# A change to a kernel

A Trainium2 kernel in raw Bass. Each change is traced through the code before it is run; then its result is given, and at the end why.

## The inputs

From the reference program:

~~~python
kernel_name = 'mk_adaln_ffn_d2_seqx_r8_b6c822'
~~~

The reference program's inputs, by name, type and shape:

~~~text
x: float32 [8, 256, 128]
cond_64: float32 [8, 64]
mask_BxS_bf1: bool [8, 256]
L0_cond_g_norm: float32 [128]
L0_cond_Wq: float32 [128, 1024]
L0_cond_Wkv: float32 [128, 128]
L0_cond_q_scale: float32 [64]
L0_cond_k_scale: float32 [64]
L0_cond_null_attn_bias: float32 [16]
L0_cond_w0: float32 [1, 128]
L0_cond_b0: float32 [128]
L0_cond_g0: float32 [128]
L0_cond_w1: float32 [128, 128]
L0_cond_b1: float32 [128]
L0_cond_g1: float32 [128]
L0_cond_w2: float32 [128, 16]
L0_cond_b2: float32 [16]
L0_cond_Wout: float32 [1024, 128]
L0_cond_g_out: float32 [128]
L0_ffn_Wr: float32 [128, 8]
L0_ffn_rb: float32 [8]
L0_ffn_W1: float32 [8, 128, 256]
L0_ffn_W2: float32 [8, 256, 128]
L0_ffn_W3: float32 [8, 128, 256]
L0_ffn_Ws1: float32 [128, 256]
L0_ffn_Ws2: float32 [256, 128]
L0_ffn_Ws3: float32 [128, 256]
L1_cond_wt: float32 [8, 128]
L1_cond_wg: float32 [8, 64]
L1_cond_w_gate: float32 [8, 128, 64]
L1_cond_w_up: float32 [8, 128, 64]
L1_cond_w_down: float32 [8, 64, 128]
L1_cond_sw_gate: float32 [128, 128]
L1_cond_sw_up: float32 [128, 128]
L1_cond_sw_down: float32 [128, 128]
L1_ffn_attn_mask: bool [512, 512]
L1_ffn_Wg: float32 [128, 16]
L1_ffn_Wq: float32 [16, 128, 64]
L1_ffn_bq: float32 [16, 64]
L1_ffn_Wkv: float32 [16, 128, 128]
L1_ffn_bkv: float32 [16, 128]
L1_ffn_Wo: float32 [16, 64, 128]
L1_ffn_bo: float32 [128]
L1_ffn_ln_g: float32 [128]
L1_ffn_ln_b: float32 [128]
~~~

## The kernel

This version passes the check below. Parts that the changes do not touch are left out, as marked.

~~~python
from contextlib import ExitStack
import concourse.bass as bass
from concourse import mybir
F32 = mybir.dt.float32
F32R = mybir.dt.float32r
BF16 = mybir.dt.bfloat16
I32 = mybir.dt.int32
U8 = mybir.dt.uint8
ALU = mybir.AluOpType
ACT = mybir.ActivationFunctionType
AX = mybir.AxisListType.X
P = 128
B, S, D = 8, 256, 128
T = S // P
HEADS, DH = 16, 64
PAIRS = HEADS // 2
GROUPS = HEADS // 4
E = 8
HID = 256
HC = HID // P
# ... lines 21 to 23 left out
BIG = 1e30
# ... lines 25 to 34 left out
PIECES = 10
PIECES_AT = 8
# ... lines 37 to 44 left out
MATS = [("w1m", D), ("w2m", HEADS), ("wg", E), ("ident", P), ("sel", E // 2 * P)]
NMATS = sum(n for _, n in MATS)
KT = S + 2
# ... lines 48 to 57 stand in the diff
NGU = X0 + 3
QROUNDS = 5
RSQRT_STEPS = 8
PRE_STEPS = 1 + RSQRT_STEPS
NORM_STEPS = 3 + RSQRT_STEPS
ROUTE_STEPS = 8
def offsets(parts):
    at, out = 0, {}
# ... lines 66 to 72 left out
def piece_at(b, h):
    at = b * HEADS + h - PIECES_AT if isinstance(b, int) else PIECES
    return at if 0 <= at < PIECES else None
# ... lines 76 to 81 left out
def m_use(name, b, has):
    return m_first(b) + m_order(has).index(name)
def d_use(name, m):
    return m * ND + D_ALL.index(name)
def each_reversed(ap):
    return bass.AP(ap.tensor, ap.offset + P - 1, [list(ap.ap[0]), [P, 4], [-1, P]])
def wait(eng, sem, value):
    if isinstance(value, int) and value <= 0:
        return
    eng.wait_ge(sem, value)
class Steps:
    def __init__(self, eng, sem, per):
        self.eng, self.sem, self.per = eng, sem, per
    def start(self, b):
        self.b, self.k = b, 0
    def link(self, ins):
        self.k += 1
        ins.then_inc(self.sem, 1)
        self.eng.wait_ge(self.sem, self.b * self.per + self.k)
    def end(self):
        assert self.k == self.per, (self.k, self.per)
def build(nc, x_in, mask_in, split_in, down_in, rows_in, krows_in, cols_in, mats_in, rel_dram, out):
    with ExitStack() as ctx:
        def sb(name, shape, dt=F32):
            return ctx.enter_context(nc.sbuf_tensor(name, shape, dt))
        def sem(name):
            return ctx.enter_context(nc.semaphore(name))
        def bank(name):
            return ctx.enter_context(nc.psum_tensor(name, [P, 512], F32))
        bank_s = [bank("bank_s0"), bank("bank_s1")]
        bank_pt = bank("bank_pt")
        bank_pv = bank("bank_pv")
        bank_m = bank("bank_m")
# ... lines 115 to 117 left out
        krows, cols, mats = sb("krows", [P, NKROWS]), sb("cols", [P, len(COLS)]), sb("mats", [P, NMATS])
        x_sb = sb("x_sb", [P, B * T, D])
# ... lines 120 to 126 stand in the diff
        kscale = sb("kscale", [P, 1])
        cond_logit = sb("cond_logit", [P, B * E])
        null_out = sb("null_out", [P, D])
        xn = sb("xn", [P, T, D])
        xnT_hi, xnT_lo = sb("xnT_hi", [P, S], F32R), sb("xnT_lo", [P, S], F32R)
        q_raw = sb("q_raw", [P, T, HEADS * DH])
# ... lines 133 to 150 stand in the diff
        act_g, gated = sb("act_g", [P, 512]), sb("gated", [P, 512])
        hid = sb("hid", [P, X1 * S])
        acc = sb("acc", [P, T, D])
        lg, chosen, top8, ldiff, w_tok = (sb(n, [P, T, E]) for n in ("lg", "chosen", "top8", "ldiff", "w_tok"))
        cand, cand_left = sb("cand", [P, T, 2 * E]), sb("cand_left", [P, T, 2 * E])
        lsum = sb("lsum", [P, T])
# ... lines 157 to 163 stand in the diff
        cond_rep = later[0:DH, HEAD:HEAD + B * P].rearrange("p (b n) -> p b n", b=B)
        stage = [hid[:, 0:PIECE], hid[:, PIECE:2 * PIECE]]
# ... lines 166 to 172 stand in the diff
        def hi(name, a=0, n=None):
            at, size = so[name]
            return w_hi[:, at + a:at + a + (size if n is None else n)]
        def lo(name, a=0, n=None):
            at, size = so[name]
# ... lines 178 to 188 left out
        ident = mat("ident")
# ... lines 190 to 193 left out
        rel_stored, out_stored = sem("rel_stored"), sem("out_stored")
        bias_loaded = [sem(f"bias_loaded{g}") for g in range(GROUPS)]
        hi_split, lo_split = sem("hi_split"), sem("lo_split")
        head_hi, head_lo = sem("head_hi"), sem("head_lo")
        net_pe, net_act, net_dve, rel_ready = sem("net_pe"), sem("net_act"), sem("net_dve"), sem("rel_ready")
        set_pe, set_dve = sem("set_pe"), sem("set_dve")
        steps_pre, steps_norm, steps_route, steps_last = (sem(n) for n in ("steps_pre", "steps_norm", "steps_route", "steps_last"))
        sum_ready = sem("sum_ready")
# ... lines 202 to 208 stand in the diff
        yn_ready = sem("yn_ready")
        g_full, act_ready, g_read = sem("g_full"), sem("act_ready"), sem("g_read")
        u_full, u_read = sem("u_full"), sem("u_read")
        diff_ready, tanh_ready, w_ready = sem("diff_ready"), sem("tanh_ready"), sem("w_ready")
        resid_ready, norm_ready, out_ready = sem("resid_ready"), sem("norm_ready"), sem("out_ready")
# ... lines 214 to 217 left out
        KT_ZEROED, NK_READY, NK_COLUMNS, NV_COPIED, COND_COPIED0, COND_COPIED1, LOGIT, SET = range(1, 9)
        @block.sync
        def _(sp):
# ... lines 221 to 236 left out
            for c in range(PIECES):
                if c >= 2:
                    sp.wait_ge(lo_split, c - 1)
                a, b = piece(c)
                sp.dma_start(stage[c % 2][:, 0:b - a], split_in[:, a:b]).then_inc(ld_piece[c], 16)
# ... lines 242 to 248 stand in the diff
        @block.tensor
        def _(pe):
            def split3(dst, a_hi, a_lo, b_hi, b_lo):
                nc.tensor.matmul(dst, a_hi, b_hi, start=True, stop=False)
                nc.tensor.matmul(dst, a_lo, b_hi, start=False, stop=False)
# ... lines 254 to 277 stand in the diff
                wait(pe, pt_copied, n)
                p = prob[:, h % 4, :]
                nc.tensor.transpose(bank_pt[:, 0:P], p[:, SB0:SB0 + P], ident)
                nc.tensor.transpose(bank_pt[:, P:2 * P], p[:, SB1:SB1 + P], ident)
                nc.tensor.transpose(bank_pt[:, 2 * P:3 * P], p[:, SB1 + P:SB1 + 2 * P], ident).then_inc(pt_full, 1)
            def values(h, b):
                n = b * HEADS + h
                pe.wait_ge(pt_copied, n + 1)
                if h == 0:
                    pe.wait_ge(val_ready, b + 1)
                if h % 4 == 0:
                    wait(pe, on_ready, b * GROUPS + h // 4)
                pt, o = probT[:, h % 2, :], (h % 4) * DH
                out0 = bank_pv[:, o:o + DH]
                out1 = bank_pv[:, 4 * DH + o:4 * DH + o + DH]
                nc.tensor.matmul(out0, pt[:, 0:P], val[:, 0, :], start=True, stop=True)
                nc.tensor.matmul(out1, pt[:, P:2 * P], val[:, 0, :], start=True, stop=False)
                nc.tensor.matmul(out1, pt[:, 2 * P:3 * P], val[:, 1, :], start=False, stop=True).then_inc(pv_done, 1)
# ... lines 296 to 310 left out
            def x_transposes(b, has):
                take_m("XT", b, has)
                pe.wait_ge(xn_ready, b + 2)
                for t in range(T):
                    mm = nc.tensor.transpose(bank_m[:, t * P:(t + 1) * P], xn[:, t, :], ident)
                mm.then_inc(m_full, 1)
# ... lines 317 to 327 left out
            def k_transposes(b, has):
                take_m("KT", b, has)
                pe.wait_ge(kn_ready, b + 2)
                for t in range(T):
                    mm = nc.tensor.transpose(bank_m[:, t * P:(t + 1) * P], kn[:, t, :], ident)
                mm.then_inc(m_full, 1)
# ... lines 334 to 375 left out
            def weight_rows(r, m):
                take_d(f"WB{r}", m)
                for j in range(2):
                    mm = nc.tensor.matmul(bank_d[:, j * S:(j + 1) * S], sel[:, (2 * r + j) * P:(2 * r + j + 1) * P],
                                          wT[:], start=True, stop=True)
                mm.then_inc(d_full, 1)
            def layer1_down(m):
                take_d("DOWN", m)
                for t in range(T):
                    for j in range(X1):
                        mm = nc.tensor.matmul(bank_d[:, t * D:(t + 1) * D], hid[:, j * S + t * P:j * S + (t + 1) * P],
                                              dn("wd", j), start=(j == 0), stop=(j == X1 - 1))
                mm.then_inc(d_full, 1)
            def turn(b, has):
# ... lines 390 to 406 stand in the diff
                        pe.wait_ge(lo_split, PIECES)
                    if moe and h == 6:
                        tok_transposes("YT", yn, yn_ready, m)
                    if tail:
                        if h == 0:
                            tok_transposes("X1T", acc, None, m1)
                        if h == 1:
# ... lines 414 to 419 stand in the diff
                        values(HEADS - 1, m)
                    if moe and 6 < h < 6 + X0:
# ... lines 422 to 429 stand in the diff
                        if h == 5:
                            layer1_down(m1)
                    if moe and 7 <= h < 7 + X0:
                        expert_down(h - 7, m)
                    if pre and h in Q_AT:
# ... lines 435 to 446 stand in the diff
            def hidden_transposes(layer):
                pe.wait_ge(net_dve, (HS0, HS1)[layer])
                for t in range(2):
                    mm = nc.tensor.transpose(bank_pt[:, t * P:(t + 1) * P], hs[:, t, :], ident)
                mm.then_inc(net_pe, 1)
            first = parts(-1)
# ... lines 453 to 455 left out
            for t in range(2):
                mm = nc.tensor.matmul(bank_pv[:, t * D:(t + 1) * D], hT[:, t * P:(t + 1) * P], mat("w1m"),
# ... lines 458 to 469 left out
            pe.wait_ge(set_dve, NK_READY)
            nc.tensor.transpose(bank_s[1][:, 0:P], nk_unit, ident).then_inc(set_pe, 1)
            nc.tensor.transpose(bank_s[0][:, 0:P], row("nv"), ident).then_inc(set_pe, 1)
            for half, dst in enumerate((bank_u, bank_g)):
                for i in range(4):
                    b0 = (4 * half + i) * DH
                    mm = nc.tensor.transpose(dst[0:DH, i * P:(i + 1) * P], row("cond")[:, b0:b0 + DH], ident)
# ... lines 477 to 482 stand in the diff
                                      start=True, stop=True)
# ... lines 484 to 490 stand in the diff
            mm.then_inc(set_pe, 1)
            for b in (0, 1):
                if b == 1:
                    pe.wait_ge(set_dve, SET)
# ... lines 495 to 500 left out
        def _(act):
            def split_hi(c):
                act.wait_ge(ld_piece[c], 16)
                a, b = piece(c)
                nc.scalar.activation(w_hi[:, a:b], stage[c % 2][:, 0:b - a], ACT.Copy).then_inc(hi_split, 1)
            def net_tanh(layer):
                act.wait_ge(net_dve, (TANH0_IN, TANH1_IN)[layer])
                nc.scalar.activation(hs, hb, ACT.Tanh, scale=0.5).then_inc(net_act, 1)
# ... lines 509 to 524 stand in the diff
            def copy_x(b, has):
                copy_m("XT", b, has, xnT_hi[:], col("g_norm")).then_inc(m_hi, 1)
            def copy_q_round(r, b, has):
                if r == 0:
                    wait(act, qn_ready, (b + 1) * GROUPS)
                copy_m(f"Q{r}", b, has, q_raw[:, r // 2, r % 2 * 512:(r % 2 + 1) * 512]).then_inc(m_free, 1)
            def copy_kv(b, has):
                wait(act, val_ready, b + 1)
# ... lines 533 to 541 stand in the diff
                p = prob[:, h % 4, :]
                for t, (at, w) in enumerate(((SB0, P + 1), (SB1, S + 1))):
# ... lines 544 to 561 left out
            def copy_hi(name, scale, m):
                act.wait_ge(d_full, d_use(name, m) + 1)
                nc.scalar.activation(yT_hi[:], bank_d[:, 0:S], ACT.Copy, scale=scale).then_inc(d_hi, 1)
            def route_tanh(i, m):
                act.wait_ge(diff_ready, 2 * m + i + 1)
                nc.scalar.activation(ldiff[:], ldiff[:], ACT.Tanh, scale=1.0 if i == 0 else 0.5).then_inc(tanh_ready, 1)
            def turn(b, has):
# ... lines 569 to 574 stand in the diff
                        copy_x(b, has)
                    if pre and h == 12:
# ... lines 577 to 581 left out
                    if tail:
# ... lines 583 to 586 left out
                        if h == 3:
                            act.wait_ge(d_full, d_use("WT", m1) + 1)
                            nc.scalar.activation(wT[:], bank_d[0:E, 0:S], ACT.Copy).then_inc(d_free, 1)
                        if h in (1, 2, 3):
                            gate_act(X0 + h - 1, m1)
                    if moe and 6 < h < 6 + X0:
# ... lines 593 to 622 stand in the diff
            nc.scalar.activation(w_hi[:, 0:HEAD], stage_head, ACT.Copy).then_inc(head_hi, 1)
            copy_x(-1, first)
            copy_q_round(0, -1, first)
            copy_q_round(1, -1, first)
            net_tanh(1)
# ... lines 628 to 636 stand in the diff
                turn(b, parts(b))
            with act.Fori(2, B - 1) as b:
# ... lines 639 to 642 left out
        def _(pool):
            def split_lo(c):
                pool.wait_ge(hi_split, c + 1)
                a, b = piece(c)
                nc.gpsimd.tensor_tensor(w_lo[:, a:b], stage[c % 2][:, 0:b - a], w_hi[:, a:b].bitcast(F32),
                                        ALU.subtract).then_inc(lo_split, 1)
# ... lines 649 to 656 left out
            def square(k, b, has):
# ... lines 658 to 660 left out
                if k < 4:
                    src = q_raw[:, k // 2, k % 2 * 512:(k % 2 + 1) * 512]
                    dst = sq[:, k % 2, :]
                else:
                    src = kv_raw[:, :, 0:DH]
                    dst = sq[:, k % 2, 0:T * DH].rearrange("p (t d) -> p t d", t=T)
                nc.gpsimd.tensor_tensor(dst, src, src, ALU.mult).then_inc(sq_ready, 1)
# ... lines 668 to 684 stand in the diff
                        batch_mask(h, b)
                        if h - 1 in Q_AT:
                            square(Q_AT[h - 1], b, has)
                        if h == 7:
                            square(4, b, has)
                    if has["tail"] and h == 1:
                        pool.wait_ge(d_free, d_use("X1T", b - 2))
# ... lines 692 to 710 stand in the diff
                if h % 4 == 0:
# ... lines 712 to 720 left out
        def _(dve):
            V = nc.vector
            chain = Steps(dve, sem("steps_set"), 0)
# ... lines 724 to 728 left out
            def rsqrt(steps, y, x, tmp):
                rsqrt_begin(steps, y, x, tmp)
                rsqrt_end(steps, y, x, tmp)
            def rsqrt_begin(steps, y, x, tmp):
                steps.link(V.tensor_scalar(y.bitcast(I32), x.bitcast(I32), -0.5, RSQRT_MAGIC, ALU.mult, ALU.add))
                steps.link(V.tensor_tensor(tmp, y, y, ALU.mult))
                steps.link(V.scalar_tensor_tensor(out=tmp, in0=tmp, scalar=-0.5, in1=x, op0=ALU.mult, op1=ALU.mult))
                steps.link(V.scalar_tensor_tensor(out=y, in0=tmp, scalar=1.5, in1=y, op0=ALU.add, op1=ALU.mult))
            def rsqrt_end(steps, y, x, tmp):
                steps.link(V.tensor_tensor(tmp, y, y, ALU.mult))
                steps.link(V.scalar_tensor_tensor(out=tmp, in0=tmp, scalar=HALLEY_A, in1=x, op0=ALU.mult, op1=ALU.mult))
                steps.link(V.scalar_tensor_tensor(out=tmp, in0=tmp, scalar=HALLEY_B, in1=tmp, op0=ALU.add, op1=ALU.mult))
                steps.link(V.scalar_tensor_tensor(out=y, in0=tmp, scalar=1.875, in1=y, op0=ALU.add, op1=ALU.mult))
# ... lines 742 to 754 left out
            def normalise_values(g, b):
                dve.wait_ge(pv_done, b * HEADS + 4 * g + 4)
                V.reciprocal(r_sum[:], s_sum[:, :, 4 * g:4 * g + 4]).then_inc(sum_ready, 1)
                dve.wait_ge(sum_ready, b * GROUPS + g + 1)
                V.tensor_tensor(on[:, g % 2].rearrange("p t (h d) -> p t h d", h=4),
                                bank_pv[:].rearrange("p (t h d) -> p t h d", t=T, h=4),
                                r_sum[:, :, :, None].broadcast_to([P, T, 4, DH]), ALU.mult).then_inc(on_ready, 1)
# ... lines 762 to 789 stand in the diff
                    i = V.tensor_scalar(xn[:, t, :], x_sb[:, n, :], x_mv[:, n, 0:1], x_rstd[:, bass.ds(n, 1)],
                                        ALU.subtract, ALU.mult)
# ... lines 792 to 796 left out
            def sum_squares(k, b):
                dve.wait_ge(sq_ready, (b + 1) * QROUNDS + k + 1)
                if k < 4:
                    dst, n = ss[:, k * E:(k + 1) * E], 512
                else:
                    dst, n = ss[:, T * HEADS:T * HEADS + T], T * DH
# ... lines 803 to 809 left out
            def normalise_k(b):
                rsqrt_end(pre_steps, rn[:], ss[:], rn_tmp[:])
                pre_steps.end()
                for t in range(T):
                    i = V.tensor_scalar(kn[:, t, :].rearrange("p (c d) -> p c d", c=2),
# ... lines 815 to 820 stand in the diff
                                ALU.subtract).then_inc(val_ready, 1)
            def token_low(name, i, scale, m):
                dve.wait_ge(d_hi, 2 * m + i + 1)
                V.scalar_tensor_tensor(out=yT_lo[:], in0=bank_d[:, 0:S], scalar=scale, in1=yT_hi[:].bitcast(F32),
                                       op0=ALU.mult, op1=ALU.subtract).then_inc(d_free, 1)
            def route(i, m):
# ... lines 827 to 830 left out
                src = bank_d[:, 0:T * E].rearrange("p (t e) -> p t e", t=T)
# ... lines 832 to 899 left out
            def last_stats(m):
                last_steps.start(m)
                dve.wait_ge(d_free, d_use("DOWN", m) + 1)
                for t in range(T):
                    stat = V.bn_stats(o_stat[:, t, :], norm[:, t, :])
                last_steps.link(stat)
                carry_wait(HEADS + 1)
                for t in range(T):
# ... lines 908 to 915 stand in the diff
                                        ALU.subtract, ALU.mult)
                last_steps.link(i)
# ... lines 918 to 920 left out
            def turn(b, has):
                att, pre, moe, tail = (has[n] for n in ("att", "pre", "moe", "tail"))
                m, m1 = b - 1, b - 2
                for h in range(HEADS):
# ... lines 925 to 930 left out
                    if moe and h == 3:
# ... lines 932 to 937 stand in the diff
                        if h in (1, 2, 3):
                            gate_up(X0 + h - 1, m1)
                    if moe and 6 < h < 6 + X0:
                        gate_up(h - 6, m)
                    ahead = h + LEAD
# ... lines 943 to 950 left out
                    if tail:
                        if h == 1:
                            route(1, m1)
                        if h == 2:
                            route_weights(1, m1)
# ... lines 956 to 963 stand in the diff
                            add_expert(h - 7, m)
                    if pre:
# ... lines 966 to 977 left out
                    if tail:
# ... lines 979 to 986 stand in the diff
                if layer == 0:
# ... lines 988 to 995 left out
                for t in range(2):
                    stat = V.bn_stats(y_stat[:, t, :], hb[:, t, :])
# ... lines 998 to 1033 left out
            def null_key():
# ... lines 1035 to 1037 left out
                V.tensor_scalar(kscale[:], kscale[:], -SCALE_QK, None, ALU.mult)
                chain.link(V.tensor_reduce(v, nk_sq[:, 0:DH], AX, ALU.add))
# ... lines 1040 to 1046 stand in the diff
            dve.wait_ge(net_pe, HW2)
# ... lines 1048 to 1058 stand in the diff
            for k in range(1, QROUNDS):
                sum_squares(k, -1)
# ... lines 1061 to 1069 stand in the diff
            for half, src in enumerate((bank_u, bank_g)):
                dve.wait_ge(set_pe, COND_T0 + half)
                V.tensor_copy(cond_rep[:, 4 * half:4 * half + 4, :],
                              src[0:DH, :].rearrange("p (b n) -> p b n", b=4)).then_inc(set_dve, 1)
# ... lines 1074 to 1128 left out
~~~

## The check

Each version is built for the chip and then run in the instruction-level simulator with its race detector on. The run must end, and the outputs must be finite and agree with the reference within bounds. A version can fail by a data race, a semaphore race, a deadlock, NaN or inf, wrong values, a read of memory that it has not written, or a refusal by the build. The simulator fills memory that was never written with NaN and refuses most reads of bytes that still belong to an earlier tile. The race detector takes semaphore waits and drains, with what follows from them, as order. Queue order serves between TensorE's matmuls and transposes, except in the row-tile case below; on another engine it does not order a compute instruction's write after an earlier compute instruction's read, whatever the distance. It also counts as data races, when nothing orders them, two engines on one PSUM bank and 32-partition quadrant, reads included; two matmuls from different row tiles of one tiling mode into one bank and quadrant; and two Pool instructions in which different Q7 cores both read or both write the same 16 partitions, the cores being counted from each operand's start partition. A wait on an engine's compute instruction covers its earlier compute instructions. Most reads of SBUF or PSUM bytes last written under another tensor's name are refused, padding included.

## Change 1, to the kernel above

~~~diff
--- before.py
+++ after.py
@@ -48,10 +48,12 @@
 SB1, SB0 = 0, KT
 SW = KT + P + 2
 REL = S + P
-M_ALL = [("QT1", "att"), ("XT", "pre"), ("Q0", "pre"), ("OT3", "moe"), ("Q1", "pre"), ("WO", "moe"), ("Q2", "pre"),
-         ("QT2", "att"), ("Q3", "pre"), ("KV", "pre"), ("OT0", "att"), ("QT3", "att"), ("OT1", "att"),
-         ("QT0", "pre"), ("KT", "pre"), ("OT2", "att")]
+M_ALL = [("QP2", "att"), ("QP3", "att"), ("XT", "pre"), ("Q0", "pre"), ("OT3", "moe"), ("Q1", "pre"), ("WO", "moe"),
+         ("Q2", "pre"), ("QP4", "att"), ("QP5", "att"), ("Q3", "pre"), ("KV", "pre"), ("OT0", "att"), ("QP6", "att"),
+         ("QP7", "att"), ("OT1", "att"), ("QP0", "pre"), ("KT", "pre"), ("QP1", "pre"), ("OT2", "att")]
 Q_AT = {1: 0, 2: 1, 3: 2, 5: 3}
+PAIRS_AT = {0: 3, 4: 4, 5: 5, 8: 6, 9: 7}
+FIRST_PAIRS_AT = {11: 0, 13: 1}
 LEAD = 3
 D_ALL = ["YT", "LOG0"] + [f"D{e}" for e in range(X0)] + ["X1T", "LOG1", "WT", "WB0", "WB1", "DOWN"]
 ND = len(D_ALL)
@@ -120,7 +122,6 @@
         bias_all = sb("bias_all", [P, HEADS, S + 1])
         bias_b = sb("bias_b", [P, HEADS, SW])
         mask_u8 = sb("mask_u8", [P, B, S], U8)
-        mask_add = sb("mask_add", [P, B, SW], BF16)
         mask_row, idle = sb("mask_row", [P, SW]), sb("idle", [P, HEADS + 2])
         x_stat, x_mv = sb("x_stat", [P, B * T, 6]), sb("x_mv", [P, B * T, 2])
         x_var, x_rstd, x_tmp = sb("x_var", [P, B * T]), sb("x_rstd", [P, B * T]), sb("x_tmp", [P, B * T])
@@ -133,18 +134,18 @@
         kv_raw = sb("kv_raw", [P, T, 2 * DH])
         sq = sb("sq", [P, 2, 512])
         ss, rn, rn_tmp = sb("ss", [P, T * HEADS + T]), sb("rn", [P, T * HEADS + T]), sb("rn_tmp", [P, T * HEADS + T])
-        qn = sb("qn", [P, T, HEADS * DH])
+        qn = sb("qn", [P, T, HEADS, 2 * DH])
         kn = sb("kn", [P, T, P])
         val = sb("val", [P, T, DH])
-        kT = sb("kT", [P, SW])
-        qT = sb("qT", [P, 2, 2, S])
+        kT_hi, kT_lo = sb("kT_hi", [P, SW], F32R), sb("kT_lo", [P, SW], F32R)
+        qT = sb("qT", [P, 2, 2, S], F32R)
         prob = sb("prob", [P, 4, SW])
         s_min, s_sum = sb("s_min", [P, 4, T]), sb("s_sum", [P, T, HEADS])
         probT = sb("probT", [P, 2, 3 * P])
         r_sum = sb("r_sum", [P, T, 4])
         on = sb("on", [P, 2, T, 4 * DH])
         oT = sb("oT", [P, PAIRS, S])
-        y_raw, yn = sb("y_raw", [P, T, D]), sb("yn", [P, T, D])
+        yn = sb("yn", [P, T, D])
         y_stat, y_mv, y_var = sb("y_stat", [P, T, 6]), sb("y_mv", [P, T, 2]), sb("y_var", [P, T])
         y_rstd, y_tmp = sb("y_rstd", [P, T]), sb("y_tmp", [P, T])
         yT_hi, yT_lo = sb("yT_hi", [P, S], F32R), sb("yT_lo", [P, S], F32R)
@@ -157,7 +158,7 @@
         wT = sb("wT", [E, S])
         o_stat, o_mv, o_var = sb("o_stat", [P, T, 6]), sb("o_mv", [P, T, 2]), sb("o_var", [P, T])
         o_rstd, o_tmp = sb("o_rstd", [P, T]), sb("o_tmp", [P, T])
-        norm, resid, out_sb = sb("norm", [P, T, D]), sb("resid", [P, T, D]), sb("out_sb", [P, T, D])
+        norm, resid = sb("norm", [P, T, D]), sb("resid", [P, T, D])
         rows = oT[:].rearrange("p a s -> p (a s)")[:, 0:NROWS]
         later = bias_b[:].rearrange("p h w -> p (h w)")
         stage_head = later[:, 0:HEAD]
@@ -166,7 +167,7 @@
         hb, hs = (act_g[:, i * 2 * D:(i + 1) * 2 * D].rearrange("p (t d) -> p t d", t=2) for i in range(2))
         hT = gated[:, 0:2 * D]
         rel = prob[0:HEADS, 3, 0:REL]
-        nv_rep, nk_sq, nk_unit = yn[:, 0, :], y_raw[:, 0, :], y_raw[:, 1, :]
+        nv_rep, nk_sq, nk_unit = yn[:, 0, :], acc[:, 0, :], acc[:, 1, :]
         so, do, ro, ko, mo = offsets(SPLIT), offsets(DOWN), offsets(ROWS), offsets(KROWS), offsets(MATS)
         def piece(c):
             return HEAD + c * PIECE, min(HEAD + (c + 1) * PIECE, NSPLIT)
@@ -202,7 +203,8 @@
         m_full, m_free, m_hi = sem("m_full"), sem("m_free"), sem("m_hi")
         d_full, d_free, d_hi = sem("d_full"), sem("d_free"), sem("d_hi")
         xn_ready, sq_ready, ss_ready = sem("xn_ready"), sem("sq_ready"), sem("ss_ready")
-        qn_ready, kn_ready, val_ready = sem("qn_ready"), sem("kn_ready"), sem("val_ready")
+        qm_ready, qh_ready, qn_ready = sem("qm_ready"), sem("qh_ready"), sem("qn_ready")
+        kn_ready, val_ready, k_hi = sem("kn_ready"), sem("val_ready"), sem("k_hi")
         batch_bias, mask_ready = sem("batch_bias"), sem("mask_ready")
         s_full, s_read, p_ready = sem("s_full"), sem("s_read"), sem("p_ready")
         pt_full, pt_copied, pv_done, on_ready = sem("pt_full"), sem("pt_copied"), sem("pv_done"), sem("on_ready")
@@ -242,7 +244,7 @@
             out_v = out.rearrange("b (t p) d -> b p t d", p=P)
             def store(m):
                 sp.wait_ge(out_ready, m + 1)
-                sp.dma_start(out_v[m], out_sb[:]).then_inc(out_stored, 16)
+                sp.dma_start(out_v[m], norm[:]).then_inc(out_stored, 16)
             for m in range(B):
                 store(m)
             sp.wait_ge(out_stored, 16 * B)
@@ -254,24 +256,24 @@
                 return nc.tensor.matmul(dst, a_hi, b_lo, start=False, stop=True)
             def take_m(name, b, has):
                 wait(pe, m_free, m_use(name, b, has))
-            def q_transposes(g, bq, b, has):
-                take_m(f"QT{g}", b, has)
-                pe.wait_ge(qn_ready, bq * GROUPS + g + 1)
+            def q_transposes(p, bq, b, has):
+                take_m(f"QP{p}", b, has)
+                pe.wait_ge(qn_ready, bq * GROUPS + p // 2 + 1)
                 for j in range(2):
                     for t in range(T):
-                        c = (2 * g + j) * P
-                        mm = nc.tensor.transpose(bank_m[:, (j * T + t) * P:(j * T + t + 1) * P], qn[:, t, c:c + P], ident)
+                        mm = nc.tensor.transpose(bank_m[:, (j * T + t) * P:(j * T + t + 1) * P], qn[:, t, 2 * p + j, :],
+                                                 ident)
                 mm.then_inc(m_full, 1)
             def scores(h, bq, use=None):
-                g, j, o = h // 4, h % 4 // 2, DH * (h % 2)
                 if use is not None:
                     pe.wait_ge(m_free, use + 1)
                 wait(pe, s_read, bq * HEADS + h - 1)
-                q = qT[o:o + DH, g % 2, j, :]
-                dst = bank_s[h % 2]
-                nc.tensor.matmul(dst[:, SB0:SB0 + P + 1], q[:, 0:P], kT[o:o + DH, SB0:SB0 + P + 1], start=True, stop=True)
-                nc.tensor.matmul(dst[:, SB1:SB1 + S + 1], q[:, P:2 * P], kT[o:o + DH, SB1:SB1 + S + 1],
-                                 start=True, stop=True).then_inc(s_full, 1)
+                q = qT[:, h // 2 % 2, h % 2, :]
+                for t, (at, w) in enumerate(((SB0, P + 2), (SB1, S + 2))):
+                    dst = bank_s[h % 2][:, at:at + w]
+                    nc.tensor.matmul(dst, q[:, t * P:(t + 1) * P], kT_hi[:, at:at + w], start=True, stop=False)
+                    mm = nc.tensor.matmul(dst, q[:, t * P:(t + 1) * P], kT_lo[:, at:at + w], start=False, stop=True)
+                mm.then_inc(s_full, 1)
             def p_transposes(h, b):
                 n = b * HEADS + h
                 pe.wait_ge(p_ready, n + 1)
@@ -390,17 +392,18 @@
                 att, pre, moe, tail = (has[n] for n in ("att", "pre", "moe", "tail"))
                 m, m1 = b - 1, b - 2
                 for h in range(HEADS):
+                    if att and h == 0:
+                        q_transposes(2, b, b, has)
+                    ahead = h + LEAD
+                    if att and ahead < HEADS:
+                        scores(ahead, b, m_use(f"QP{ahead // 2}", b, has) if ahead % 2 == 0 else None)
+                    if pre and ahead >= HEADS:
+                        n = ahead - HEADS
+                        scores(n, b + 1, m_use(("KT", "QP1")[n // 2], b, has) if n % 2 == 0 else None)
                     if moe and h == 2:
                         o_transposes(3, m, b, has)
                     if moe and h == 3:
                         out_projection(b, has)
-                    ahead = h + LEAD
-                    if att and ahead < HEADS:
-                        scores(ahead, b, m_use(f"QT{ahead // 4}", b, has) if ahead % 4 == 0 else None)
-                    if pre and ahead >= HEADS:
-                        scores(ahead - HEADS, b + 1, m_use("KT", b, has) if ahead == HEADS else None)
-                    if pre and h == 1:
-                        x_transposes(b, has)
                     if pre and h == 12:
                         k_transposes(b, has)
                     if isinstance(b, int) and b == 1 and h == 6:
@@ -414,6 +417,9 @@
                             logits("LOG1", "wt", m1)
                         if h == 3:
                             weight_transposes(m1)
+                    if pre and h == 1:
+                        x_transposes(b, has)
+                    if tail:
                         if h in (1, 2, 3):
                             gate_up(X0 + h - 1, m1)
                     if moe and h == 0:
@@ -422,8 +428,10 @@
                         gate_up(h - 6, m)
                     if att:
                         p_transposes(h, b)
-                    if att and h in (0, 4, 8):
-                        q_transposes(h // 4 + 1, b, b, has)
+                    if att and h in PAIRS_AT:
+                        q_transposes(PAIRS_AT[h], b, b, has)
+                    if pre and h in FIRST_PAIRS_AT:
+                        q_transposes(FIRST_PAIRS_AT[h], b + 1, b, has)
                     if tail:
                         if h in (3, 4):
                             weight_rows(h - 3, m1)
@@ -435,12 +443,12 @@
                         q_round(Q_AT[h], b, has)
                     if pre and h == 6:
                         kv_round(b, has)
-                    if pre and h == 11:
-                        q_transposes(0, b + 1, b, has)
+                    if att and h == 6:
+                        values(h - 1, b)
                     if moe and h == 6:
                         logits("LOG0", "wr", m)
                         gate_up(0, m)
-                    if att and h >= 1:
+                    if att and h >= 1 and h != 6:
                         values(h - 1, b)
                     if att and h in (6, 10, 14):
                         o_transposes((h - 6) // 4, b, b, has)
@@ -477,6 +485,7 @@
                 mm.then_inc(set_pe, 1)
             q_transposes(0, 0, -1, first)
             k_transposes(-1, first)
+            q_transposes(1, 0, -1, first)
             pe.wait_ge(set_dve, COND_COPIED1)
             for b in range(B):
                 mm = nc.tensor.matmul(bank_d[:, b * E:(b + 1) * E], cond_rep[:, b, :], mat("wg")[0:DH, :],
@@ -484,7 +493,7 @@
             mm.then_inc(set_pe, 1)
             scores(0, 0, m_use("KT", -1, first))
             scores(1, 0)
-            scores(2, 0)
+            scores(2, 0, m_use("QP1", -1, first))
             pe.wait_ge(ld_down, 16)
             for j in range(PAIRS):
                 mm = nc.tensor.matmul(bank_u[:, 0:D], nv_rep, dn("wout", j), start=(j == 0), stop=(j == PAIRS - 1))
@@ -509,16 +518,20 @@
             def copy_m(name, b, has, dst, scale=None):
                 u = m_use(name, b, has)
                 wait(act, m_full, u + 1)
-                src = each_reversed(bank_m[:]) if name[1] == "T" and name[0] in "QO" else bank_m[:, 0:dst.free_size()]
+                src = each_reversed(bank_m[:]) if name[0:2] in ("QP", "OT") else bank_m[:, 0:dst.free_size()]
                 if scale is None:
                     i = nc.scalar.activation(dst, src, ACT.Copy)
                 else:
                     i = nc.scalar.activation(dst, src, ACT.Copy, scale=scale)
                 return i
-            def copy_q(g, b, has):
-                bq = b + 1 if g == 0 else b
-                wait(act, s_full, bq * HEADS + 4 * g - 4)
-                copy_m(f"QT{g}", b, has, qT[:, g % 2, :, :].rearrange("p j (t s) -> p (j t) s", t=T)).then_inc(m_free, 1)
+            def copy_q(p, bq, b, has):
+                wait(act, s_full, bq * HEADS + 2 * p - 2)
+                copy_m(f"QP{p}", b, has, qT[:, p % 2, :, :].rearrange("p j (t s) -> p (j t) s", t=T)).then_inc(m_free, 1)
+            def q_high(g, b):
+                act.wait_ge(qm_ready, (b + 1) * GROUPS + g + 1)
+                nc.scalar.activation(qn[:, :, 4 * g:4 * g + 4, 0:DH].bitcast(F32R),
+                                     q_raw[:, :, 4 * g * DH:4 * (g + 1) * DH].rearrange("p t (h d) -> p t h d", d=DH),
+                                     ACT.Copy).then_inc(qh_ready, 1)
             def copy_o(g, b, has):
                 copy_m(f"OT{g}", b, has,
                        oT[:, 2 * g:2 * g + 2, :].rearrange("p j (t s) -> p (j t) s", t=T)).then_inc(m_free, 1)
@@ -533,9 +546,9 @@
                 copy_m("KV", b, has, kv_raw[:].rearrange("p t n -> p (t n)")).then_inc(m_free, 1)
             def copy_k(b, has):
                 wait(act, s_full, (b + 1) * HEADS)
-                copy_m("KT", b, has, kT[:, SB1:SB1 + S], kscale[:, 0:1])
-                nc.scalar.activation(kT[:, SB0:SB0 + P], bank_m[:, 0:P], ACT.Copy,
-                                     scale=kscale[:, 0:1]).then_inc(m_free, 1)
+                copy_m("KT", b, has, kT_hi[:, SB1:SB1 + S], kscale[:, 0:1])
+                nc.scalar.activation(kT_hi[:, SB0:SB0 + P], bank_m[:, 0:P], ACT.Copy,
+                                     scale=kscale[:, 0:1]).then_inc(k_hi, 1)
             def exps(h, b):
                 n = b * HEADS + h
                 act.wait_ge(s_read, n + 1)
@@ -569,6 +582,8 @@
                 att, pre, moe, tail = (has[n] for n in ("att", "pre", "moe", "tail"))
                 m, m1 = b - 1, b - 2
                 for h in range(HEADS):
+                    if att and h == 0:
+                        copy_q(2, b, b, has)
                     if moe and h == 2:
                         copy_o(3, b, has)
                     if pre and h == 1:
@@ -593,30 +608,32 @@
                         gate_act(h - 6, m)
                     if att:
                         copy_pt(h, b)
-                    if att and h in (0, 4, 8):
-                        copy_q(h // 4 + 1, b, has)
+                    if att and h in PAIRS_AT:
+                        copy_q(PAIRS_AT[h], b, b, has)
+                    if pre and h in FIRST_PAIRS_AT:
+                        copy_q(FIRST_PAIRS_AT[h], b + 1, b, has)
                     if tail and h == 5:
                         act.wait_ge(d_full, d_use("DOWN", m1) + 1)
-                        wait(act, out_ready, m1)
+                        wait(act, out_stored, 16 * m1)
                         nc.scalar.activation(norm[:].rearrange("p t d -> p (t d)"), bank_d[:, 0:T * D],
                                              ACT.Copy).then_inc(d_free, 1)
                     if pre and h in Q_AT:
                         copy_q_round(Q_AT[h], b, has)
                     if pre and h == 6:
                         copy_kv(b, has)
-                    if pre and h == 11:
-                        copy_q(0, b, has)
                     if moe and h == 6:
                         gate_act(0, m)
                     if att and h in (6, 10, 14):
                         copy_o((h - 6) // 4, b, has)
-                    if piece_at(b, h) is not None:
-                        split_hi(piece_at(b, h))
                     ahead = h + LEAD
                     if att and ahead < HEADS:
                         exps(ahead, b)
                     if pre and ahead >= HEADS:
                         exps(ahead - HEADS, b + 1)
+                    if pre and 10 <= h < 10 + GROUPS:
+                        q_high(h - 10, b)
+                    if piece_at(b, h) is not None:
+                        split_hi(piece_at(b, h))
             first = parts(-1)
             net_tanh(0)
             act.wait_ge(ld_head, 16)
@@ -628,9 +645,14 @@
             copy_q_round(2, -1, first)
             copy_q_round(3, -1, first)
             copy_kv(-1, first)
-            copy_q(0, -1, first)
-            act.wait_ge(set_dve, NK_COLUMNS)
+            act.wait_ge(set_dve, KT_ZEROED)
+            q_high(0, -1)
+            q_high(1, -1)
+            copy_q(0, 0, -1, first)
             copy_k(-1, first)
+            copy_q(1, 0, -1, first)
+            q_high(2, -1)
+            q_high(3, -1)
             for h in range(LEAD):
                 exps(h, 0)
             for b in (0, 1):
@@ -668,17 +690,20 @@
             def normalise_q(g, b, has):
                 if g == 0:
                     pool.wait_ge(steps_pre, (b + 2) * PRE_STEPS)
-                    if has["att"]:
-                        pool.wait_ge(m_full, m_use("QT3", b, has) + 1)
-                c = slice(4 * g * DH, 4 * (g + 1) * DH)
+                q = q_raw[:, :, 4 * g * DH:4 * (g + 1) * DH].rearrange("p t (h d) -> p t h d", d=DH)
                 inverse = rn[:, 0:T * HEADS].rearrange("p (t h) -> p t h", t=T)[:, :, 4 * g:4 * g + 4]
-                nc.gpsimd.tensor_tensor(qn[:, :, c].rearrange("p t (h d) -> p t h d", d=DH),
-                                        q_raw[:, :, c].rearrange("p t (h d) -> p t h d", d=DH),
-                                        inverse[:, :, :, None].broadcast_to([P, T, 4, DH]), ALU.mult).then_inc(qn_ready, 1)
+                nc.gpsimd.tensor_tensor(q, q, inverse[:, :, :, None].broadcast_to([P, T, 4, DH]),
+                                        ALU.mult).then_inc(qm_ready, 1)
+            def q_low(g, b):
+                pool.wait_ge(qh_ready, (b + 1) * GROUPS + g + 1)
+                heads = qn[:, :, 4 * g:4 * g + 4, :]
+                nc.gpsimd.tensor_tensor(heads[:, :, :, DH:2 * DH],
+                                        q_raw[:, :, 4 * g * DH:4 * (g + 1) * DH].rearrange("p t (h d) -> p t h d", d=DH),
+                                        heads[:, :, :, 0:DH], ALU.subtract).then_inc(qn_ready, 1)
             def turn(b, has):
                 for h in range(HEADS):
-                    if piece_at(b, h) is not None:
-                        split_lo(piece_at(b, h))
+                    if has["pre"] and 11 <= h < 11 + GROUPS:
+                        q_low(h - 11, b)
                     if has["pre"] and 10 <= h < 10 + GROUPS:
                         normalise_q(h - 10, b, has)
                     if has["pre"]:
@@ -692,19 +717,23 @@
                         wait(pool, out_ready, b - 2)
                         nc.gpsimd.tensor_tensor(resid[:], acc[:], krow("ln_b")[:, None, :].broadcast_to([P, T, D]),
                                                 ALU.add).then_inc(resid_ready, 1)
-                    if has["tail"] and h == 14:
+                    if has["tail"] and h == 15:
                         pool.wait_ge(norm_ready, b - 1)
                         pool.wait_ge(resid_ready, b - 1)
-                        wait(pool, out_stored, 16 * (b - 2))
-                        nc.gpsimd.tensor_tensor(out_sb[:], norm[:], resid[:], ALU.add).then_inc(out_ready, 1)
+                        nc.gpsimd.tensor_tensor(norm[:], norm[:], resid[:], ALU.add).then_inc(out_ready, 1)
+                    if piece_at(b, h) is not None:
+                        split_lo(piece_at(b, h))
             first = parts(-1)
             pool.wait_ge(head_hi, 1)
             nc.gpsimd.tensor_tensor(w_lo[:, 0:HEAD], stage_head, w_hi[:, 0:HEAD].bitcast(F32),
                                     ALU.subtract).then_inc(head_lo, 1)
             for k in range(QROUNDS):
                 square(k, -1, first)
-            for g in range(GROUPS):
-                normalise_q(g, -1, first)
+            for g in range(GROUPS + 1):
+                if g < GROUPS:
+                    normalise_q(g, -1, first)
+                if g > 0:
+                    q_low(g - 1, -1)
             pool.wait_ge(set_dve, LOGIT)
             pool.wait_ge(head_lo, 1)
             for h in range(HEADS):
@@ -762,28 +791,31 @@
             def take_output(b, has):
                 use = m_use("WO", b, has)
                 dve.wait_ge(m_full, use + 1)
-                V.tensor_tensor(y_raw[:], bank_m[:, 0:T * D].rearrange("p (t d) -> p t d", t=T),
+                V.tensor_tensor(yn[:], bank_m[:, 0:T * D].rearrange("p (t d) -> p t d", t=T),
                                 null_out[:, None, :].broadcast_to([P, T, D]), ALU.add).then_inc(m_free, 1)
-            def output_norm(b, has):
+            def output_stats(b, has):
                 norm_steps.start(b - 1)
                 dve.wait_ge(m_free, m_use("WO", b, has) + 1)
                 for t in range(T):
-                    stat = V.bn_stats(y_stat[:, t, :], y_raw[:, t, :])
+                    stat = V.bn_stats(y_stat[:, t, :], yn[:, t, :])
                 norm_steps.link(stat)
                 carry_wait(HEADS)
                 for t in range(T):
                     stat = V.bn_aggr(y_mv[:, t, :], y_stat[:, t, :])
                 norm_steps.link(stat)
                 norm_steps.link(V.tensor_scalar(y_var[:], y_mv[:, :, 1], LN_EPS, None, ALU.add))
+            def output_scale():
                 rsqrt(norm_steps, y_rstd[:], y_var[:], y_tmp[:])
                 for t in range(T):
-                    i = V.tensor_scalar(yn[:, t, :], y_raw[:, t, :], y_mv[:, t, 0:1], y_rstd[:, t:t + 1],
+                    i = V.tensor_scalar(yn[:, t, :], yn[:, t, :], y_mv[:, t, 0:1], y_rstd[:, t:t + 1],
                                         ALU.subtract, ALU.mult)
                 i.then_inc(yn_ready, 1)
                 norm_steps.end()
             def take_mask(b):
                 wait(dve, batch_bias, (b + 1) * HEADS)
-                V.tensor_scalar(mask_row[:], mask_add[:, b + 1, :], 1.0, None, ALU.mult).then_inc(mask_ready, 1)
+                V.tensor_scalar(mask_row[:, SB1:SB1 + S], mask_u8[:, b + 1, :], -BIG, BIG, ALU.mult, ALU.add)
+                V.tensor_scalar(mask_row[:, SB0:SB0 + P], mask_u8[:, b + 1, 0:P], -BIG, BIG, ALU.mult,
+                                ALU.add).then_inc(mask_ready, 1)
             def normalise_x(b):
                 for t in range(T):
                     n = (b + 1) * T + t
@@ -815,6 +847,14 @@
                                         kv_raw[:, t, None, 0:DH].broadcast_to([P, 2, DH]),
                                         rn[:, T * HEADS + t:T * HEADS + t + 1], None, ALU.mult)
                 i.then_inc(kn_ready, 1)
+            def key_low(at, keys):
+                cs = slice(at, at + keys.free_size())
+                return V.scalar_tensor_tensor(out=kT_lo[0:DH, cs], in0=keys, scalar=kscale[0:DH, 0:1],
+                                              in1=kT_hi[0:DH, cs].bitcast(F32), op0=ALU.mult, op1=ALU.subtract)
+            def k_low(b):
+                dve.wait_ge(k_hi, b + 2)
+                key_low(SB1, bank_m[0:DH, 0:S])
+                key_low(SB0, bank_m[0:DH, 0:P]).then_inc(m_free, 1)
             def shift_values(b):
                 wait(dve, pv_done, b * HEADS)
                 V.tensor_tensor(val[:], kv_raw[:, :, DH:2 * DH], krow("nv_row")[:, None, :].broadcast_to([P, T, DH]),
@@ -908,8 +948,6 @@
                     stat = V.bn_aggr(o_mv[:, t, :], o_stat[:, t, :])
                 last_steps.link(stat)
                 last_steps.link(V.tensor_scalar(o_var[:], o_mv[:, :, 1], LN_EPS, None, ALU.add))
-            def last_rsqrt(m):
-                rsqrt(last_steps, o_rstd[:], o_var[:], o_tmp[:])
             def last_scale(m):
                 for t in range(T):
                     i = V.tensor_scalar(norm[:, t, :], norm[:, t, :], o_mv[:, t, 0:1], o_rstd[:, t:t + 1],
@@ -932,6 +970,8 @@
                         take_output(b, has)
                     if moe and h == 6:
                         token_low("YT", 0, col("g_out"), m)
+                    if pre and h == 12:
+                        k_low(b)
                     if tail:
                         if h == 0:
                             token_low("X1T", 1, 1.0, m1)
@@ -956,8 +996,10 @@
                         if h in (3, 4):
                             weight_hidden(h - 3, m1)
                     if moe:
+                        if h == 4:
+                            output_stats(b, has)
                         if h == 5:
-                            output_norm(b, has)
+                            output_scale()
                         if h == 7:
                             route_weights(0, m)
                         if 7 <= h < 7 + X0:
@@ -979,8 +1021,10 @@
                         if h == 10:
                             last_stats(m1)
                         if h == 11:
-                            last_rsqrt(m1)
-                        if h == 12:
+                            rsqrt_begin(last_steps, o_rstd[:], o_var[:], o_tmp[:])
+                        if h == 13:
+                            rsqrt_end(last_steps, o_rstd[:], o_var[:], o_tmp[:])
+                        if h == 14:
                             last_scale(m1)
             def bias_layer(layer, *meanwhile):
                 both = [P, 2, D]
@@ -1040,7 +1084,8 @@
                 chain.link(V.tensor_scalar(v, v, 1e-24, None, ALU.max))
                 rsqrt(chain, r, v, tmp)
                 V.tensor_scalar(nk_unit, row("nk"), r, None, ALU.mult).then_inc(set_dve, 1)
-            V.memset(kT[:], 0.0).then_inc(set_dve, 1)
+            V.memset(kT_hi[:].bitcast(F32), 0.0)
+            V.memset(kT_lo[:].bitcast(F32), 0.0).then_inc(set_dve, 1)
             dve.wait_ge(ld_small, 32)
             bias_layer(0, first_stats, first_tokens, lambda: None)
             bias_layer(1, lambda: x_low(-1), lambda: sum_squares(0, -1), null_key)
@@ -1048,11 +1093,9 @@
             V.memset(rel[:, S:REL], BIG)
             V.tensor_scalar(rel[:, 0:S], bank_pv[0:HEADS, 0:S], col("b2", HEADS), -1.0, ALU.add,
                             ALU.mult).then_inc(rel_ready, 1)
-            V.memset(mask_add[:, :, S:S + 2], 0.0)
-            V.memset(mask_add[:, :, SB0 + P:SW], 0.0)
+            V.memset(mask_row[:, S:S + 2], 0.0)
+            V.memset(mask_row[:, SB0 + P:SW], 0.0)
             dve.wait_ge(ld_mask, 16)
-            V.tensor_scalar(mask_add[:, :, SB1:SB1 + S], mask_u8[:], -BIG, BIG, ALU.mult, ALU.add)
-            V.tensor_scalar(mask_add[:, :, SB0:SB0 + P], mask_u8[:, :, 0:P], -BIG, BIG, ALU.mult, ALU.add)
             dve.wait_ge(ld_krows, 16)
             V.memset(cand[:, :, E:2 * E], -BIG)
             V.tensor_scalar(bias_all[:, :, S], krow("null_bias"), -1.0, None, ALU.mult)
@@ -1061,9 +1104,11 @@
             inverse_norms(-1)
             normalise_k(-1)
             dve.wait_ge(set_pe, NK_T)
-            V.tensor_scalar(kT[:, S:S + 1], bank_s[1][:, 0:1], kscale[:, 0:1], None, ALU.mult)
-            V.tensor_scalar(kT[:, SB0 + P:SB0 + P + 1], bank_s[1][:, 0:1], kscale[:, 0:1], None,
-                            ALU.mult).then_inc(set_dve, 1)
+            for at in (S, SB0 + P):
+                chain.link(V.tensor_scalar(kT_hi[:, at:at + 1], bank_s[1][:, 0:1], kscale[:, 0:1], None, ALU.mult))
+                low = key_low(at, bank_s[1][0:DH, 0:1])
+            low.then_inc(set_dve, 1)
+            k_low(-1)
             take_mask(-1)
             dve.wait_ge(set_pe, NV_T)
             V.tensor_copy(nv_rep, bank_s[0][:, 0:P]).then_inc(set_dve, 1)
~~~

### Trace

1. Inventory, in diff order.
 - `M_ALL` gets eight `QP` uses of `bank_m`, with new `PAIRS_AT` and `FIRST_PAIRS_AT`.
 - Buffers: `mask_add`, `y_raw` and `out_sb` go; `qn` doubles; `kT` becomes `kT_hi`/`kT_lo`; `qT` becomes F32R; `nk_sq`/`nk_unit` move into `acc`.
 - Semaphores `qm_ready`, `qh_ready`, `k_hi` are new.
 - SP stores `norm`. PE transposes pairs and issues four score matmuls, with some reordering.
 - ACT: `copy_q` per pair, `q_high`, `copy_k` signals `k_hi`, `norm` waits on `out_stored`, `split_hi` moves.
 - Pool: in-place normalise, `q_low`, in-place final add at h=15, `split_lo` moves.
 - DVE: `yn` in place, the norm is split, mask conversion per batch, `k_low`, last rsqrt split, setup columns.

2. Space. `SW` = 258+130 = 388. `qn` adds 8192 bytes and the second key tile 1552. Removed: 8·388·2 = 6208, plus 1024 and 1024. Net growth is 1488 bytes per partition; the full total cannot be formed from the printed lines.

3. Bank use order. PE in a full turn runs: h0 QP2, QP3; h1 XT, Q0; h2 OT3, Q1; h3 WO, Q2; h4 QP4; h5 QP5, Q3; h6 KV, OT0; h8 QP6; h9 QP7; h10 OT1; h11 QP0; h12 KT; h13 QP1; h14 OT2. That equals `M_ALL` entry by entry. Setup filters to XT, Q0–Q3, KV, QP0, KT, QP1, which matches both PE and ACT. The last attention turn drops the `pre` names consistently. `m_first` is left out.

4. Is a `qT` slot overwritten early? `copy_q` waits `s_full` for `bq * HEADS + 2 * p - 2`. For p=2 this is 2 scores (heads 0, 1), the users of slot 0. For p=3 it is 4, and `scores(3)` is issued at h=0 before QP3. For p=5 it is 8, and head 7 is issued at h=4. For p=7 it is 12, head 11 at h=8. QP0 of the next batch needs head 13 (h=10), QP1 needs head 15 (h=12). Readers wait in turn: head 4 on QP2, head 8 on QP4 (copied at h=4), head 14 on QP7, next head 0 on KT (later than QP0), next head 2 on QP1. No overwrite and no cycle.

5. Score arithmetic. `qn` holds high in columns 0:64 and low in 64:128, so the transpose stacks them on partitions. `kn` repeats the key over `c=2`, so `kT_hi` gives (qh+ql)·kh. `kT_lo` is zero on partitions 64:128 by memset and `key_low` writes only 0:DH, giving qh·kl. Widths 130 and 258 end at 388 and 258, inside one 512-float bank. The second `start=True` clears the bits of the whole bank's quadrants, as the Trainium skill's PSUM page says, but the first group has already finished. Columns 257 and 387 are zeroed, so no NaN comes in.

6. `q_raw` and `qn` hazards. In-place normalise follows the squares through `steps_pre`. `q_high(g)` waits `qm_ready` (b+1)·4+g+1; `q_low` waits the matching `qh_ready`. The next `copy_q_round(0)` waits `qn_ready` at (b+1)·4, hence the previous turn's four `q_low`. Does removing Pool's wait on `QT3` expose `qn`? Pool no longer writes it until `qh_ready`; ACT reaches `q_high(0)` at h=10 after `copy_q(7)` at h=9 waited for the `m_full` of QP7. Closed by that chain. The prior `q_low` reads are covered by the later `qm_ready`.

7. Cycle over ACT, Pool and PE at h=10..14? Pool h10 normalise 0, ACT end of h10 high 0, Pool h11 low 0 then normalise 1, PE h11 QP0, ACT h11 `copy_q(0)`, then high 1. Each waits on an earlier item. For b=0 the moved splits fit: Pool `split_lo(2)` follows normalise 0, ACT `split_hi(2)` follows `q_high(0)`. PE now issues QP0 before the expert-down matmul at h=11; this is safe if DVE ends `pre_steps` before its h=11 `add_expert`. The calls at 966 to 977 are left out, so no fault is shown.

8. `k_low`. ACT's `copy_k` waits `s_full` (b+1)·16, writes `kT_hi`, raises `k_hi`. DVE waits b+2, reads `bank_m` and `kT_hi`, writes `kT_lo`, raises `m_free`. Head 15's reads of both key tiles finish before `k_hi`. The next `scores(0)` waits for `m_free`, which carries ACT's writes too. `key_low` has one PSUM tensor and one SBUF tensor, both starting at partition 0: legal. DVE at h=12 waits for ACT's h=12 copy, which needs head 15 from PE, which needs head 13 read at DVE h=10; no loop.

9. Setup. Memset raises `KT_ZEROED` before ACT writes the keys. ACT no longer waits `NK_COLUMNS`, but it writes 0:256 and 258:386, while DVE writes 256 and 386. PE waits `COND_COPIED1`, later than `NK_COLUMNS`, before scores. `k_low(-1)` waits `copy_k(-1)`, which needs high 0, high 1 and QP0; Pool's loop runs norm0, norm1, low0, norm2, low1. DVE already ended `normalise_k(-1)`. PE's QP1 then waits for DVE's `m_free`. It drains.

10. Mask. `mask_row` pads 256:258 and 386:388 are memset once; `take_mask` fills the rest after `ld_mask`. 1·(-1e30)+1e30 is 0, and 0 gives 1e30. Overwriting waits `batch_bias`.

11. `yn` in place. `take_output` at h=3 waits `m_full` of WO, which is after PE's old YT transposes and, first time, the `nv_rep` matmuls. The statistics are linked before the scale writes. `nk_unit` in `acc` is used by PE in setup only, long before expert sums, and under the same tensor name.

12. `norm`. ACT at h=5 waits `out_stored` 16·m1: 0, 16, 32. Store m1 cannot start before this rewrite leads to `out_ready` m1+1, so no other DMA can fill the count. DVE scales at h=14, Pool adds at h=15 after `norm_ready`. The rsqrt still has 4+4 links, so the step count holds. `resid` is rewritten only after `out_ready`.

13. PE moves. XT after LOG1 at h=1: LOG1 needs DVE's X1T low from h=0, which needs ACT at h=0, not `copy_x`. Scores placed before OT3/WO need only heads read two turns earlier. Values before LOG0 at h=6 add no new producer.

14. F32R check. The memsets go through `bitcast(F32)`, zeros being exact; whether the builder objects to that producer is not shown by the skill. Real data are written as F32R by ACT or DVE.

15. Forecast: no fault found. The riskiest new access is DVE's rewrite of `kT_lo` beside PE scores; `wait(act, s_full, (b + 1) * HEADS)` followed by `dve.wait_ge(k_hi, b + 2)` closes it. Residual risk lies in left-out DVE placement and the F32R producer rule.

Verdict before the run: it passes the check (chance of passing: 79 in 100).

### Result

The version passed the check.

## Why change 1 passed

A near version deadlocked:

~~~text
DeadlockException: Deadlock detected!
simulate(): machine quiescent with 27 timeline(s) still parked — deadlock:
  core 0 I-2938: parked on SemWait { wait: SyncWait { sync_type: semaphore, id: 148, ant_name: Some("qm_ready"), wait_mode: sem_ge_imm, wait_value: Some(5), wait_reg: None }, receive_overhead_ns: 8 }
  core 0 I-3902: parked on SemWait { wait: SyncWait { sync_type: semaphore, id: 124, ant_name: Some("hi_split"), wait_mode: sem_ge_imm, wait_value: Some(3), wait_reg: None }, receive_overhead_ns: 35 }
[cut]
~~~

From that version to this one (the hunks that bear on the fault; 16 others are left out):

~~~diff
--- before.py
+++ after.py
@@ -696,10 +703,8 @@
             def turn(b, has):
                 for h in range(HEADS):
-                    if piece_at(b, h) is not None:
-                        split_lo(piece_at(b, h))
+                    if has["pre"] and 11 <= h < 11 + GROUPS:
+                        q_low(h - 11, b)
                     if has["pre"] and 10 <= h < 10 + GROUPS:
                         normalise_q(h - 10, b, has)
-                    if has["pre"] and 11 <= h < 11 + GROUPS:
-                        q_low(h - 11, b)
                     if has["pre"]:
                         batch_mask(h, b)
@@ -713,8 +718,10 @@
                         nc.gpsimd.tensor_tensor(resid[:], acc[:], krow("ln_b")[:, None, :].broadcast_to([P, T, D]),
                                                 ALU.add).then_inc(resid_ready, 1)
-                    if has["tail"] and h == 14:
+                    if has["tail"] and h == 15:
                         pool.wait_ge(norm_ready, b - 1)
                         pool.wait_ge(resid_ready, b - 1)
                         nc.gpsimd.tensor_tensor(norm[:], norm[:], resid[:], ALU.add).then_inc(out_ready, 1)
+                    if piece_at(b, h) is not None:
+                        split_lo(piece_at(b, h))
             first = parts(-1)
             pool.wait_ge(head_hi, 1)
~~~

The easiest place to break was turn b=0 at h=10, where the new ACT–Pool handshake meets the weight split. `PIECES_AT = 8` puts piece 2 there. ACT runs `q_high(0, 0)`, which waits for `qm_ready` 5, and only then `split_hi(2)`, which raises `hi_split` to 3.

In the near version, Pool ran `split_lo(piece_at(b, h))` at the head of the step. `split_lo(2)` waits `pool.wait_ge(hi_split, c + 1)`, that is 3, and stands before `normalise_q(0, ...)`, whose completion gives `qm_ready` 5. Each queue waited for what the other issues later. The message prints exactly these values: `qm_ready` 5 and `hi_split` 3. Its ids name no engines, but the code ties the first to ACT and the second to Pool.

This version puts `split_lo` last in Pool's step, after `q_low` and `normalise_q`. Pool raises `qm_ready` to 5, ACT passes `q_high(0, 0)`, issues `split_hi(2)`, and Pool then passes. Pieces 3 to 7, at h=11 to 15, have the same safe order. The deciding rule comes from the code's in-order waits: a queue blocked on a semaphore does not reach its later instructions. The pass says nothing of a run on a chip: not run.

The trace in hindsight. The forecast was right. Step 7 decided it: "Pool `split_lo(2)` follows normalise 0, ACT `split_hi(2)` follows `q_high(0)`" is the order the near version lacked. Step 15 instead named `kT_lo` as the riskiest access; its closing waits do hold.

Step 13 is false in "heads read two turns earlier": `scores(h + 3)` needs the reads up to head h+1, and with `LEAD = 3` that head belongs to step h-2, two head steps earlier, normally in the same turn.

Step 7 left DVE's placement open on left-out lines, step 2 the space total, and step 14 the builder's view of the `bitcast(F32)` memsets. The pass settles all three for this check.

To carry over. When a change adds a semaphore round trip between two in-order queues that already hand work to each other in the same step, write both queues' waits and increments in issue order for a step where both handshakes occur, here b=0, h=10, and check that the two do not each wait for something behind the other's wait.
